# Earlier first GELUs and activation-table load in the FFN, and the gate-logit evacuation shared by the scalar and vector engines

A Trainium2 kernel in raw Bass, reviewed for correctness before it was run.

## The reference

~~~python
import numpy as np
import jax
import jax.numpy as jnp
def _softmax(x, axis=-1):
    return jax.nn.softmax(x, axis=axis)
def _gelu(x):
    return jax.nn.gelu(x, approximate=True)
def _silu(x):
    return jax.nn.silu(x)
def _sigmoid(x):
    return jax.nn.sigmoid(x)
def _layernorm(x, axis=-1, eps=1e-05):
    m = jnp.mean(x, axis=axis, keepdims=True)
    v = jnp.var(x, axis=axis, keepdims=True)
    return (x - m) / jnp.sqrt(v + eps)
def _scatter_add(tgt, idx, src, axis=0):
    return tgt.at[idx].add(src)
def _segment_sum(src, seg, n):
    return jax.ops.segment_sum(src, seg, n)
kernel_name = 'mk_gps_d1_gnn_r32_0899ed'
def setup_inputs(seed: int=0):
    np.random.seed(seed)
    _w = jnp.asarray
    def _rec_inputs():
        import jax
        import jax.numpy as jnp
        _gk = jax.random.key(seed)
        x = -8.776e-05 + 1 * jax.random.normal(jax.random.fold_in(_gk, 1), (625, 256), jnp.float32)
        src = jax.random.randint(jax.random.fold_in(_gk, 2), (20000,), 0, 625, jnp.int32)
        dst = jax.random.randint(jax.random.fold_in(_gk, 3), (20000,), 0, 625, jnp.int32)
        _o = jnp.argsort(dst, stable=True)
        src = src[_o]
        dst = dst[_o]
        return (x, src, dst)
    x, src, dst = _rec_inputs()
    def _L0_gnn_setup():
        import jax, jax.numpy as jnp
        import numpy as np
        N_NODES = 625
        key = jax.random.key(seed)
        k1, k2, k3, k4 = jax.random.split(key, 4)
        d = 256
        E = 10000
        x = jax.random.normal(k1, (N_NODES, d), dtype=jnp.float32)
        edge_index = jax.random.randint(k2, (2, E), 0, N_NODES, dtype=jnp.int64)
        limit = float(np.sqrt(6.0 / (d + d)))
        W_l = jax.random.uniform(k3, (d, d), dtype=jnp.float32, minval=-limit, maxval=limit)
        W_r = jax.random.uniform(k4, (d, d), dtype=jnp.float32, minval=-limit, maxval=limit)
        b_r = jnp.zeros((d,), dtype=jnp.float32)
        return {'x': x, 'edge_index': edge_index, 'W_l': W_l, 'W_r': W_r, 'b_r': b_r}
    _L0_gnn_all = _L0_gnn_setup()
    _L0_gnn_in = {k: v for k, v in _L0_gnn_all.items() if k in ('W_l', 'W_r', 'b_r')}
    del _L0_gnn_all
    def _L0_mix_setup():
        import jax, jax.numpy as jnp
        import numpy as np
        A, Bc, Cc = (0.5, 1.0, 1.0)
        H = 8
        EPS = 1e-12
        def _normalize(t):
            n = jnp.linalg.norm(t, axis=-1, keepdims=True)
            return t / jnp.maximum(n, EPS)
        key = jax.random.key(seed)
        ks = jax.random.split(key, 5)
        B, N, C = (8, 64, 256)
        D = C // H
        x = jax.random.normal(ks[0], (B, N, C), dtype=jnp.float32)
        Wqkv = jax.random.normal(ks[1], (3 * H * D, C), dtype=jnp.float32) * 0.02
        bqkv = jnp.zeros((3 * H * D,), dtype=jnp.float32)
        Wproj = jax.random.normal(ks[2], (C, H * D), dtype=jnp.float32) * 0.02
        bproj = jnp.zeros((C,), dtype=jnp.float32)
        temperature = jnp.ones((1, H, 1, 1), dtype=jnp.float32)
        return {'x': x, 'Wqkv': Wqkv, 'bqkv': bqkv, 'Wproj': Wproj, 'bproj': bproj, 'temperature': temperature}
    _L0_mix_all = _L0_mix_setup()
    _L0_mix_in = {k: v for k, v in _L0_mix_all.items() if k in ('Wqkv', 'bqkv', 'Wproj', 'bproj', 'temperature')}
    del _L0_mix_all
    def _L0_ffn_setup():
        import jax, jax.numpy as jnp
        import numpy as np
        C = 256
        HID = 1024
        E = 8
        TEMP = 1.0
        key = jax.random.key(seed)
        ks = jax.random.split(key, 7)
        x = jax.random.normal(ks[0], (8, 512, C), dtype=jnp.float32)
        W1 = jax.random.normal(ks[1], (C, HID), dtype=jnp.float32) * 0.02
        b1 = jnp.zeros((HID,), dtype=jnp.float32)
        Wg = jax.random.normal(ks[2], (HID, E), dtype=jnp.float32) * 0.02
        bg = jnp.zeros((E,), dtype=jnp.float32)
        Wd = jax.random.normal(ks[3], (E, HID, C), dtype=jnp.float32) * 0.02
        bd = jnp.zeros((E, C), dtype=jnp.float32)
        return {'x': x, 'W1': W1, 'b1': b1, 'Wg': Wg, 'bg': bg, 'Wd': Wd, 'bd': bd}
    _L0_ffn_all = _L0_ffn_setup()
    _L0_ffn_in = {k: v for k, v in _L0_ffn_all.items() if k in ('W1', 'b1', 'Wg', 'bg', 'Wd', 'bd')}
    del _L0_ffn_all
    return {'x': x, 'src': src, 'dst': dst, 'L0_gnn_W_l': _L0_gnn_in['W_l'], 'L0_gnn_W_r': _L0_gnn_in['W_r'], 'L0_gnn_b_r': _L0_gnn_in['b_r'], 'L0_mix_Wqkv': _L0_mix_in['Wqkv'], 'L0_mix_bqkv': _L0_mix_in['bqkv'], 'L0_mix_Wproj': _L0_mix_in['Wproj'], 'L0_mix_bproj': _L0_mix_in['bproj'], 'L0_mix_temperature': _L0_mix_in['temperature'], 'L0_ffn_W1': _L0_ffn_in['W1'], 'L0_ffn_b1': _L0_ffn_in['b1'], 'L0_ffn_Wg': _L0_ffn_in['Wg'], 'L0_ffn_bg': _L0_ffn_in['bg'], 'L0_ffn_Wd': _L0_ffn_in['Wd'], 'L0_ffn_bd': _L0_ffn_in['bd']}
def reference(x, src, dst, L0_gnn_W_l, L0_gnn_W_r, L0_gnn_b_r, L0_mix_Wqkv, L0_mix_bqkv, L0_mix_Wproj, L0_mix_bproj, L0_mix_temperature, L0_ffn_W1, L0_ffn_b1, L0_ffn_Wg, L0_ffn_bg, L0_ffn_Wd, L0_ffn_bd):
    import jax
    import jax.numpy as jnp
    def _L0_gnn_ref(x, edge_index, W_l, W_r, b_r):
        import jax, jax.numpy as jnp
        import numpy as np
        N_NODES = 625
        src, dst = (edge_index[0], edge_index[1])
        messages = x[src]
        sums = jax.ops.segment_sum(messages, dst, num_segments=N_NODES)
        counts = jax.ops.segment_sum(jnp.ones_like(dst, dtype=x.dtype), dst, num_segments=N_NODES)
        aggr = sums / jnp.maximum(counts, 1.0)[:, None]
        out = aggr @ W_l.T + x @ W_r.T + b_r
        return out
    def _L0_mix_ref(x, Wqkv, bqkv, Wproj, bproj, temperature):
        import jax, jax.numpy as jnp
        import numpy as np
        A, Bc, Cc = (0.5, 1.0, 1.0)
        H = 8
        EPS = 1e-12
        def _normalize(t):
            n = jnp.linalg.norm(t, axis=-1, keepdims=True)
            return t / jnp.maximum(n, EPS)
        B, N, C = x.shape
        D = C // H
        scale = float(D) ** 0.25
        qkv = (x @ Wqkv.T + bqkv).reshape(B, N, 3, H, D)
        qkv = jnp.transpose(qkv, (2, 0, 3, 1, 4))
        q, k, v = (qkv[0], qkv[1], qkv[2])
        q = q * scale
        v1 = jnp.concatenate([jnp.ones((B, H, N, 1), dtype=v.dtype), v], axis=-1)
        qn = _normalize(q) * (scale * temperature)
        kn = _normalize(k) * scale
        vN = v1 / N
        kv_mod = jnp.einsum('bhni,bhnj,bhne->bhije', kn, kn, vN)
        kv = jnp.einsum('bhnd,bhne->bhde', kn, vN)
        vsum = jnp.sum(vN, axis=-2)[:, :, None, :]
        y = A * jnp.einsum('bhni,bhnj,bhije->bhne', qn, qn, kv_mod) + scale ** 2 * Bc * jnp.einsum('bhnd,bhde->bhne', qn, kv) + scale ** 4 * Cc * vsum
        y_norm, y = (y[..., :1], y[..., 1:])
        y = y / y_norm
        out = jnp.transpose(y, (0, 2, 1, 3)).reshape(B, N, H * D)
        return out @ Wproj.T + bproj
    def _L0_ffn_ref(x, W1, b1, Wg, bg, Wd, bd):
        import jax, jax.numpy as jnp
        import numpy as np
        C = 256
        HID = 1024
        E = 8
        TEMP = 1.0
        orig_shape = x.shape
        xf = x.reshape(-1, orig_shape[-1])
        H = jax.nn.gelu(xf @ W1 + b1, approximate=False)
        probs = jax.nn.softmax((H @ Wg + bg) / TEMP, axis=-1)
        assign = jnp.argmax(probs, axis=-1)
        out = jnp.zeros_like(xf)
        for e in range(Wd.shape[0]):
            y = H @ Wd[e] + bd[e]
            sel = (assign == e)[:, None]
            out = out + jnp.where(sel, probs[:, e:e + 1] * y, 0.0)
        return out.reshape(orig_shape)
    edge_index = jnp.stack([src, dst])
    xn = _layernorm(x, axis=-1)
    x = x + _L0_gnn_ref(xn, edge_index, L0_gnn_W_l, L0_gnn_W_r, L0_gnn_b_r) + _L0_mix_ref(xn[None], L0_mix_Wqkv, L0_mix_bqkv, L0_mix_Wproj, L0_mix_bproj, L0_mix_temperature)[0]
    x = x + _L0_ffn_ref(_layernorm(x, axis=-1)[None], L0_ffn_W1, L0_ffn_b1, L0_ffn_Wg, L0_ffn_bg, L0_ffn_Wd, L0_ffn_bd)[0]
    return x
_drawn_inputs = setup_inputs
def setup_inputs(seed=0):
    import zlib
    import numpy as np
    out = dict(_drawn_inputs(seed))
    spreads = {'L0_gnn_b_r': (0.0, 0.1),
     'L0_mix_bqkv': (0.0, 0.384),
     'L0_mix_bproj': (0.0, 0.1),
     'L0_mix_temperature': (1.0, 0.6),
     'L0_ffn_b1': (0.0, 0.793),
     'L0_ffn_bg': (0.0, 0.542),
     'L0_ffn_bd': (0.0, 0.8)}
    factors = {'L0_mix_Wqkv': 8.0,
     'L0_mix_Wproj': 2.706,
     'L0_ffn_W1': 3.789,
     'L0_ffn_Wg': 4.095,
     'L0_ffn_Wd': 4.634}
    for name, (base, spread) in spreads.items():
        noise = np.random.default_rng([zlib.crc32(name.encode()), seed]).standard_normal(out[name].shape)
        drawn = base * np.exp(spread * noise) if base else spread * noise
        out[name] = jnp.asarray(drawn.astype(out[name].dtype))
    for name, factor in factors.items():
        out[name] = (out[name] * factor).astype(out[name].dtype)
    return out
~~~

## The kernel before

This version passed the check below.

Parts that the change does not touch are left out, as marked.

~~~python
from contextlib import ExitStack
import concourse.bass as bass
from concourse import mybir
F32 = mybir.dt.float32
F16 = mybir.dt.float16
BF16 = mybir.dt.bfloat16
I32 = mybir.dt.int32
U32 = mybir.dt.uint32
ALU = mybir.AluOpType
ACT = mybir.ActivationFunctionType
AX = mybir.AxisListType
P = 128
LN_EPS = 1e-5
NORM_EPS = 1e-12
def gps_layer(nc, x, edges, w_qkv, b_qk, b_v, w_lr, b_r, w_proj, b_proj, temp,
              w1, b1, wg, bg, wd, bd, rows_sorted, out):
    N, C = out.shape
    TP = 125
    T = N // TP
    KC = C // P
    NCH = edges.shape[2]
    GC = 5
    NG = NCH // GC
    OHB = 7
    OHW = TP * (T - 1) + P
    H = temp.shape[1]
    D = C // H
    HG = P // D
    SC2 = float(D) ** 0.5
    SC = SC2 ** 0.5
    HID = w1.shape[2]
    KH = HID // P
    E = bg.shape[0]
    HALF = [(0, (N + 1) // 2), ((N + 1) // 2, N)]
    HW = HALF[0][1]
    BANK = 512
    SPLIT = [(0, BANK), (BANK, N)]
    EB = 4
    EVEN = 112
    assert EB <= T
    assert N == T * TP and NG * GC == NCH and H == 2 * HG
    with ExitStack() as ctx:
        def sb(name, shape, dt=F32):
            return ctx.enter_context(nc.sbuf_tensor(name, shape, dt))
        def sem(name):
            return ctx.enter_context(nc.semaphore(name))
        ps = ctx.enter_context(nc.psum_tensor("ps", [P, 8, BANK], F32))
# ... lines 48 to 67 left out
        WD = E * KH * C
        OH = OHB * 2 * GC * OHW // 2
        BIG = 2 * KH * N
# ... lines 71 to 98 left out
        QB = P + 1
# ... lines 100 to 102 left out
        ge = at_sb[0:TP, 2 * T * C:2 * T * C + (T - 1) * NCH // 2].bitcast(BF16).rearrange("p (k g j) -> p k g j", k=T - 1, j=GC)
        hT = big[:, 0:KH * N].rearrange("p (k n) -> p k n", k=KH)
        hT_step = big[:, KH * N:KH * N + EB * KH * TP].rearrange("p (b k n) -> p b k n", b=EB, k=KH)
        qkT = big[:, BIG - 6 * N:BIG - 2 * N]
# ... lines 107 to 109 left out
        RW = C + rows_sorted.shape[1]
        row = sb("row", [TP, T, RW])
        RK = rows_sorted.shape[1]
# ... lines 113 to 129 left out
        MA = sb("MA", [P, 2, P])
# ... lines 131 to 135 left out
        NGB = 4
# ... lines 137 to 140 left out
        PW = N + N % 2
        lgT = yT_sb[:, 0:N]
        perm = at_sb[0:TP, 0:T * PW // 2].bitcast(BF16).rearrange("p (t n) -> p t n", t=T)
        xs = qk_sb[0:TP, 0:3 * T * C // 2].bitcast(BF16).rearrange("p (i t c) -> p i t c", i=3, t=T)
        A = at_sb[0:TP, :].rearrange("p (t n) -> p t n", t=T)
        AT = big[0:TP, 0:T * N].rearrange("p (s n) -> p s n", s=T)
# ... lines 147 to 164 left out
        STEPS = T + E - 1
# ... lines 166 to 177 left out
        in_bias = sem("in_bias")
        in_wproj = sem("in_wproj")
        in_w1 = sem("in_w1")
        in_gate = sem("in_gate")
        in_wd = sem("in_wd")
        in_bd = sem("in_bd")
        zeros_ready = sem("zeros_ready")
        ids_ready = sem("ids_ready")
        ident_ready = sem("ident_ready")
        ranks_ready = sem("ranks_ready")
        consts_ready = sem("consts_ready")
        node_ready = sem("node_ready")
        pool_chain = sem("pool_chain")
        dve_chain = sem("dve_chain")
        flag_rows = sem("flag_rows")
        flag_sum = sem("flag_sum")
        flags_ready = sem("flags_ready")
        oh_ready = sem("oh_ready")
        steps_ready = sem("steps_ready")
        wg_zero = sem("wg_zero")
        AT_ps = sem("AT_ps")
        AT_copied_a = sem("AT_copied_a")
        AT_copied_v = sem("AT_copied_v")
        lgT_ps = sem("lgT_ps")
        lgT_copied = sem("lgT_copied")
        sq_ready = sem("sq_ready")
        var2_ready = sem("var2_ready")
        std2_ready = sem("std2_ready")
        xn2_ready = sem("xn2_ready")
        x2T_ps = sem("x2T_ps")
        x2T_ready = sem("x2T_ready")
        xs_ready = sem("xs_ready")
        perm_ready = sem("perm_ready")
        oh_free = sem("oh_free")
        var_ready = sem("var_ready")
        std_ready = sem("std_ready")
        xn_ready = sem("xn_ready")
        scales_ready = sem("scales_ready")
        A_done = sem("A_done")
        A_copied_a = sem("A_copied_a")
        A_copied_v = sem("A_copied_v")
        A_ready = sem("A_ready")
        b7_full = sem("b7_full")
        b7_free = sem("b7_free")
        half_ready = sem("half_ready")
        sums_ready = sem("sums_ready")
        xT_ps = sem("xT_ps")
        xT_copied = sem("xT_copied")
        qkv_ps = sem("qkv_ps")
# ... lines 227 to 249 left out
        x2_ready = sem("x2_ready")
        f_ps = sem("f_ps")
        h_ready = sem("h_ready")
        lg_ps = sem("lg_ps")
# ... lines 254 to 266 left out
        AW = TP + 1
        TW = (T - 1) * TP
        def a_last(t):
            return ps[:, 5 + t // 4, P * (t % 4):P * (t % 4) + AW]
        def sum_parts():
            for t in range(T):
# ... lines 273 to 275 left out
        def at_block(s, t):
            return ps[0:TP, s, TP * t:TP * (t + 1)] if t < 4 else ps[0:TP, 5 + s // 4, TP * (s % 4):TP * (s % 4 + 1)]
        def at_parts():
            for s in range(T):
# ... lines 280 to 282 left out
        def act_steps(g):
            return 3
        QKV_BANKS = (7, 4, 5, 6)
        JOB_M = 0
        JOB_QKT = JOB_M + 1
        JOB_U = JOB_QKT + T
        JOB_N = JOB_U + 4
        JOBS = JOB_N + 4
        FIRST = 3
        halves = [(hg, hf) for hg in range(2) for hf in range(2)]
        def groups_past(job):
            return [g for g in (OHB + 2 * job, OHB + 2 * job + 1) if g < NG]
        def x_bank(j):
            return ps[:, 4 + j, :]
        def x2T_bank(t):
            return ps[:, (4, 5, 6, 3, 4)[t], 0:KC * TP].rearrange("p (c n) -> p c n", c=KC)
        RP_BANKS = ((0, 7), (2, 1))
        LGT_PARTS = ((0, 2 * TP), (2 * TP, N))
        ACT_AT = (0, 1, 2, 4)
        EARLY_SPLIT = ((0, TW), (TW, N))
        def f_at(again, k):
            return 2 * BANK * ((k + 1 - again) % 2)
        FIRST_PARTS = ((0, KH // 2), (KH // 2, KH - 1), (KH - 1, KH))
        units = [(hg, hf, m, pr) for hg in range(2) for hf in range(2) for m in range(T) for pr in range(2)]
        SLOTS = 3
        block = ctx.enter_context(nc.Block())
        @block.sync
        def _(sp):
# ... lines 311 to 320 left out
            sp.dma_start(w1_sb[:, :, :], w1).then_inc(in_w1, 16)
            sp.dma_start(b1_sb[:, :], b1).then_inc(in_gate, 16)
            sp.wait_ge(wg_zero, 1)
            sp.dma_start(wg_sb[:, :, 0:E], wg).then_inc(in_gate, 16)
            sp.dma_start(bg_col[0:E, :], bg).then_inc(in_gate, 16)
            sp.wait_ge(A_ready, T + 1)
            for e in range(E):
# ... lines 328 to 335 left out
        def _(pool):
# ... lines 337 to 380 left out
            step(nc.gpsimd.tensor_tensor(two_code[:, :], two_code[:, :], last, ALU.mult))
            step(nc.gpsimd.tensor_tensor(more_code[:, :], more_code[:, :], first, ALU.add))
            step(nc.gpsimd.tensor_tensor(two_code[:, :], two_code[:, :], more_code[:, :], ALU.add))
            step(nc.gpsimd.tensor_tensor(between[:, :, :], tile_of[:, :, :], first[:, None, :].broadcast_to([1, T, NG]),
                                         ALU.subtract))
# ... lines 386 to 393 left out
            pool.wait_ge(in_bias, 48)
            step(nc.gpsimd.tensor_tensor(br_sb[:, :], br_sb[:, :], bproj_sb[:, :], ALU.add))
            for t in range(T):
                ins = nc.gpsimd.tensor_tensor(xb[:, t, :], x_sb[:, t, :], br_sb[:, :], ALU.add)
            ins.then_inc(xb_ready, 1)
            nc.gpsimd.iota(node, pattern=[[TP, T]], base=0, channel_multiplier=1,
# ... lines 400 to 411 left out
        def _(act):
            act.dma_start(x_all[:, :, :], x).then_inc(in_x, 16)
            act.wait_ge(root_ready, 1)
            nc.scalar.activation(root[:, :], root[:, :], ACT.Sqrt)
            def step_rows(g, first, last):
                for j in range(first, last):
                    ins = nc.scalar.activation(oh[:, g % OHB, 0, j, :], ids_m1[:, :], ACT.Sign,
                                               bias=half_src[:, g * GC + j:g * GC + j + 1])
                return ins
            def fill(g):
                if g >= OHB:
                    act.wait_ge(oh_free, g - OHB + 1)
                step_rows(g, 0, act_steps(g)).then_inc(steps_ready, 1)
            def fill_past(job):
                for g in groups_past(job):
                    fill(g)
            def square(t):
                act.wait_ge(qk_ready, t + 1)
                nc.scalar.activation(sq[:, t, :].rearrange("p (b c) -> p b c", b=4), qk[:, t, :, 0:P], ACT.Square
                                     ).then_inc(sq_ready, 1)
            act.wait_ge(ids_ready, 1)
            act.wait_ge(half_ready, 1)
            step_rows(0, 0, 2)
            act.wait_ge(var_ready, 1)
            nc.scalar.activation(rstd[:, :], rstd[:, :], ACT.Sqrt).then_inc(std_ready, 1)
            step_rows(0, 2, act_steps(0)).then_inc(steps_ready, 1)
            for j in range(3):
                own = slice(2 * TP * j, min(2 * TP * (j + 1), N))
                act.wait_ge(xT_ps, j + 1)
                nc.scalar.copy(xnT[:, :, own], x_bank(j)[:, 0:KC * (own.stop - own.start)].rearrange(
                    "p (c n) -> p c n", c=KC)).then_inc(xT_copied, 1)
# ... lines 443 to 445 left out
            for t in range(T):
                act.wait_ge(qkv_ps, T + t + 1)
                nc.scalar.copy(vz[:, t, 0:2 * C], ps[0:TP, QKV_BANKS[(T + t) % 4], :]).then_inc(vz_ready, 1)
                if t == 0:
                    act.wait_ge(sums_ready, 1)
                    nc.scalar.activation(nrm[:, :, 0, :], nrm[:, :, 0, :], ACT.Sqrt, scale=SC2)
                    nc.scalar.activation(nrm[:, :, 1, :], nrm[:, :, 1, :], ACT.Sqrt).then_inc(std_ready, 1)
            fill(T + 1)
            fill_past(JOB_M)
            for j in range(T):
                act.wait_ge(b7_full, JOB_QKT + j + 1)
                nc.scalar.copy(qkT[:, 4 * TP * j:4 * TP * (j + 1)], ps[:, 7, 0:4 * TP]).then_inc(b7_free, 1)
                fill_past(JOB_QKT + j)
            for j in range(4):
                fill_past(JOB_U + j)
            act.wait_ge(consts_ready, 1)
            for j, (hg, hf) in enumerate(halves):
                lo, hi = HALF[hf]
                act.wait_ge(b7_full, JOB_N + j + 1)
                nc.scalar.activation(rn[:, hg, lo:hi], ps[:, 7, 0:hi - lo], ACT.Identity, bias=base_col[:, :]
                                     ).then_inc(b7_free, 1)
                fill_past(JOB_N + j)
            act.wait_ge(A_done, 1)
            for n, (sums, banks) in enumerate(sum_parts()):
                if n % 2 == 0:
                    nc.scalar.copy(sums, banks).then_inc(A_copied_a, 1)
            for u, (hg, hf, m, pr) in enumerate(units):
                lo, hi = HALF[hf]
                w = hi - lo
                act.wait_ge(s_ps, u // 2 + 1)
                if u >= NGB:
                    act.wait_ge(g_used, (u - NGB) // 2 + 1)
                b = 2 * (u % SLOTS)
                nc.scalar.activation(gsq[:, u % NGB, :, 0:w], ps[0:TP, b:b + 2, 0:w], ACT.Square,
                                     bias=sc2_col[0:TP, :]).then_inc(g_ready, 1)
            for n, (counts, blocks) in enumerate(at_parts()):
                if n in ACT_AT:
                    act.wait_ge(AT_ps, min(n + 1, T))
                    nc.scalar.copy(counts, blocks).then_inc(AT_copied_a, 1)
            def root_of(t):
                act.wait_ge(var2_ready, t + 1)
                nc.scalar.activation(rstd[:, t:t + 1], rstd[:, t:t + 1], ACT.Sqrt).then_inc(std2_ready, 1)
            def x2T_copy(t):
                act.wait_ge(x2T_ps, t + 1)
                nc.scalar.copy(x2nT[:, :, TP * t:TP * (t + 1)], x2T_bank(t)).then_inc(x2T_ready, 1)
            root_of(0)
            root_of(1)
            for t in range(2, T):
                x2T_copy(t - 2)
                root_of(t)
            x2T_copy(T - 2)
            x2T_copy(T - 1)
            act.wait_ge(in_gate, 48)
            def hidden(again):
                for k in range(KH):
                    act.wait_ge(f_ps, again * KH + k + 1)
                    at = f_at(again, k)
                    if not again and k < 2:
                        for n, (lo, hi) in enumerate(EARLY_SPLIT):
                            ins = nc.scalar.activation(hT[:, k, lo:hi], psf[:, at + BANK * n:at + BANK * n + hi - lo],
                                                       ACT.Gelu, bias=b1_sb[:, k:k + 1])
                    else:
                        ins = nc.scalar.activation(hT[:, k, :], psf[:, at:at + N], ACT.Gelu, bias=b1_sb[:, k:k + 1])
                    ins.then_inc(h_ready, 1)
            hidden(0)
            act.wait_ge(ex_in, 1)
            nc.scalar.activation(ex[:, :, :], lg[:, :, :], ACT.Exp).then_inc(ex_ready, 1)
            for c in range(KC):
                act.wait_ge(xsT_ps, c + 1)
                nc.scalar.copy(x2nT[:, c, :], psf[:, 1024 * c:1024 * c + N]).then_inc(xsT_ready, 1)
            hidden(1)
            act.wait_ge(stair_ready, 1)
            act.wait_ge(h_ready, 2 * KH)
            for n in range(EB, STEPS):
                first = act.value_load(stair[0:1, 1, n:n + 1], max_val=(T - 1) * TP)
                act.wait_ge(e_ps, n - EB + 1)
                nc.scalar.copy(hT_step[:, n % EB, :, :], hT[:, :, bass.ds(first, TP)]).then_inc(hT_staged, 1)
        @block.vector
        def _(dve):
            made = [0]
            def step(ins):
                made[0] += 1
                ins.then_inc(dve_chain, 1)
                dve.wait_ge(dve_chain, made[0])
            nc.vector.memset(root[:, :], 1.0).then_inc(root_ready, 1)
            step(nc.vector.memset(sc2_col[:, :], SC2))
            step(nc.vector.memset(bg_col[:, :], 0.0))
            nc.vector.memset(wg_sb[:, :, :], 0.0).then_inc(wg_zero, 1)
            dve.wait_ge(in_e, 16)
            nc.vector.tensor_copy(src_f[:, :], src_i[:, :])
            step(nc.vector.tensor_copy(dst_f[:, :], dst_i[:, :]))
            nc.vector.tensor_scalar(half_src[:, :], src_f[:, :], -1.0, 0.5, ALU.mult, ALU.add).then_inc(half_ready, 1)
            dve.wait_ge(in_x, 16)
            for t in range(T):
# ... lines 540 to 543 left out
            step(ins)
            nc.vector.tensor_scalar(rstd[:, :], mv[:, :, 1], LN_EPS, None, ALU.add).then_inc(var_ready, 1)
            for k in range(1, T):
                ins = nc.vector.tensor_scalar(ge[:, k - 1].rearrange("p g j -> p (g j)"), dst_f[:, :], float(TP * k), None,
# ... lines 548 to 569 left out
            def biased(t):
                dve.wait_ge(qkv_ps, t + 1)
                nc.vector.tensor_tensor(qk[:, t, :, 0:P], ps[0:TP, QKV_BANKS[t % 4], :].rearrange("p (b c) -> p b c", b=4),
                                        bqk_sb[:, :].rearrange("p (b c) -> p b c", b=4), ALU.add).then_inc(qk_ready, 1)
            def head_sums(t):
                dve.wait_ge(sq_ready, t + 1)
                return nc.vector.tensor_reduce(nrm[:, t].rearrange("p w h -> p (w h)"),
                                               sq[:, t, :].rearrange("p (h d) -> p h d", d=D), AX.X, ALU.add)
            fill(0)
            dve.wait_ge(in_bqk, 16)
# ... lines 580 to 618 left out
            for j in range(T):
                fill_past(JOB_QKT + j)
            for j, (hg, hf) in enumerate(halves):
                lo, hi = HALF[hf]
                dve.wait_ge(b7_full, JOB_U + j + 1)
                nc.vector.scalar_tensor_tensor(uq[:, hg, lo:hi], ps[:, 7, 0:hi - lo], ks[:, hg:hg + 1],
                                               qT[:, hg, lo:hi], ALU.add, ALU.mult).then_inc(b7_free, 1)
                fill_past(JOB_U + j)
            for j in range(4):
                fill_past(JOB_N + j)
            dve.wait_ge(A_done, 1)
            for n, (sums, banks) in enumerate(sum_parts()):
                if n % 2:
                    nc.vector.tensor_copy(sums, banks).then_inc(A_copied_v, 1)
# ... lines 633 to 648 left out
            for k in range(4):
                hg, (lo, hi) = k // 2, HALF[k % 2]
                dve.wait_ge(g_used, T * (k + 1))
                nc.vector.scalar_tensor_tensor(yT[:, hg, lo:hi], ps[:, 6 + k % 2, 0:hi - lo], vs[:, hg:hg + 1],
                                               rn[:, hg, lo:hi], ALU.add, ALU.mult).then_inc(y_left, 1)
                dve.wait_ge(y_left, k + 1)
                nc.vector.tensor_scalar(yT[:, hg, lo:hi], yT[:, hg, lo:hi], bv_sb[:, hg:hg + 1], None, ALU.add
                                        ).then_inc(y_ready, 1)
                if k == 0:
                    step(nc.vector.reciprocal(rn[:, 1, :], rn[:, 1, :]))
            for n, (counts, blocks) in enumerate(at_parts()):
                if n not in ACT_AT:
                    dve.wait_ge(AT_ps, min(n + 1, T))
                    nc.vector.tensor_copy(counts, blocks).then_inc(AT_copied_v, 1)
            dve.wait_ge(xb_ready, 1)
            for t in range(T):
                a, rest = (ps[0:TP, b, :] for b in RP_BANKS[t % 2])
                dve.wait_ge(rest_ps, t + 1)
                step(nc.vector.tensor_tensor(xb[:, t, :], xb[:, t, :], rest[:, 0:C], ALU.add))
                dve.wait_ge(rp_ps, t + 1)
                nc.vector.scalar_tensor_tensor(x2[:, t, :], a[:, 0:C], cnt[:, t:t + 1], xb[:, t, :],
                                               ALU.mult, ALU.add).then_inc(x2_ready, 1)
                dve.wait_ge(x2_ready, t + 1)
                step(nc.vector.bn_stats(bn[:, t, :], x2[:, t, :]))
                step(nc.vector.bn_aggr(mv[:, t, :], bn[:, t, :]))
                nc.vector.tensor_scalar(rstd[:, t:t + 1], mv[:, t, 1:2], LN_EPS, None, ALU.add).then_inc(var2_ready, 1)
                dve.wait_ge(std2_ready, t + 1)
                step(nc.vector.reciprocal(rstd[:, t:t + 1], rstd[:, t:t + 1]))
                nc.vector.tensor_scalar(x2n[:, t, :], x2[:, t, :], mv[:, t, 0:1], rstd[:, t:t + 1],
                                        ALU.subtract, ALU.mult).then_inc(xn2_ready, 1)
            dve.wait_ge(xn2_ready, T)
            step(nc.vector.tensor_copy(xs[:, 0], x2n))
            step(nc.vector.tensor_tensor(v[:, :, :], x2n, xs[:, 0], ALU.subtract))
            step(nc.vector.tensor_copy(xs[:, 1], v[:, :, :]))
            step(nc.vector.tensor_tensor(v[:, :, :], v[:, :, :], xs[:, 1], ALU.subtract))
            nc.vector.tensor_copy(xs[:, 2], v[:, :, :]).then_inc(xs_ready, 1)
            step(nc.vector.tensor_reduce(part_sum[:, :], ident[:, :].rearrange("p (j d) -> p d j", d=D)[:, 0:E, :],
                                         AX.X, ALU.add))
            dve.wait_ge(in_gate, 48)
            dve.wait_ge(lgT_ps, 1)
            for lo, hi in LGT_PARTS:
                nc.vector.tensor_scalar(lgT[:, lo:hi], psf[:, 4 * BANK + lo:4 * BANK + hi], bg_col[:, :], None, ALU.add
                                        ).then_inc(lgT_copied, 1)
            dve.wait_ge(lg_ps, 1)
            lg_ps_all = ps[0:TP, 6, 0:T * E].rearrange("p (t e) -> p t e", e=E)
            step(nc.vector.tensor_reduce(mx[:, :], lg_ps_all, AX.X, ALU.max))
            mxb = mx[:, :, None].broadcast_to([TP, T, E])
            nc.vector.tensor_tensor(lg[:, :, :], lg_ps_all, mxb, ALU.subtract).then_inc(ex_in, 1)
            dve.wait_ge(ex_in, 1)
            step(nc.vector.scalar_tensor_tensor(eq[:, :, :], lg[:, :, :], 0.0,
                                                erank[:, None, :].broadcast_to([TP, T, E]),
                                                ALU.is_equal, ALU.mult))
            step(nc.vector.tensor_reduce(rk[:, :], eq[:, :, :], AX.X, ALU.max))
            nc.vector.tensor_tensor(eq[:, :, :], eq[:, :, :], rk[:, :, None].broadcast_to([TP, T, E]),
                                    ALU.is_equal).then_inc(rank_in, 1)
            dve.wait_ge(rank_in, 1)
            dve.wait_ge(ex_ready, 1)
            step(nc.vector.tensor_reduce(se[:, :], ex[:, :, :], AX.X, ALU.add))
            step(nc.vector.reciprocal(se[:, :], se[:, :]))
            nc.vector.tensor_tensor(selp, eq[:, :, :], se[:, :, None].broadcast_to([TP, T, E]), ALU.mult)
            dve.wait_ge(rank_ps, 1)
            pre = ps[0:TP, 5, 0:T * E].rearrange("p (t e) -> p e t", e=E)
            step(nc.vector.tensor_copy(tot[:, 1:E * T + 1].rearrange("p (e t) -> p e t", e=E),
                                       ps[0:TP, 7, 0:T * E].rearrange("p (t e) -> p e t", e=E)))
            step(nc.vector.tensor_tensor_scan(ahead[:, :, :].rearrange("p e t -> p (e t)"), ones_c[0:TP, 0:T * E],
                                              tot[:, 0:E * T], 0.0, ALU.mult, ALU.add))
            step(nc.vector.tensor_tensor(at_e[:, :, :], ahead[:, :, :], pre, ALU.add))
            step(nc.vector.tensor_tensor(at_e[:, :, :], at_e[:, :, :], eq[:, :, :].rearrange("p t e -> p e t"),
                                         ALU.mult))
            step(nc.vector.tensor_reduce(pos_f[:, :], at_e[:, :, :].rearrange("p e t -> p t e"), AX.X, ALU.add))
            nc.vector.tensor_copy(pos[:, :], pos_f[:, :]).then_inc(pos_ready, 1)
            for t in range(T):
                nc.vector.tensor_scalar(perm[:, t, :], node_ids[:, 0:PW], pos_f[:, t:t + 1], None, ALU.is_equal
                                        ).then_inc(perm_ready, 1)
            step(nc.vector.tensor_tensor(past[:, :, :], ahead[0:1, 1:E, 0:1].broadcast_to([1, E - 1, T - 1]),
                                         thr[0:1, None, 1:T].broadcast_to([1, E - 1, T - 1]), ALU.is_gt))
            step(nc.vector.tensor_reduce(end_at[:, :], past[:, :, :], AX.X, ALU.add))
            step(nc.vector.tensor_tensor(end_at[:, :], end_at[:, :], erank[0:1, 0:E - 1], ALU.subtract))
            step(nc.vector.tensor_tensor(ended[:, :, :], step_m[:, :, None].broadcast_to([1, STEPS, E - 1]),
                                         end_at[:, None, :].broadcast_to([1, STEPS, E - 1]), ALU.is_gt))
            step(nc.vector.tensor_reduce(stair_e[:, :], ended[:, :, :], AX.X, ALU.add))
            step(nc.vector.scalar_tensor_tensor(stair_t[:, :], step_m[:, :], float(E), stair_e[:, :],
                                                ALU.add, ALU.subtract))
            nc.vector.tensor_copy(stair_f[:, 0, :], stair_e[:, :])
            nc.vector.tensor_scalar(stair_f[:, 1, :], stair_t[:, :], float(TP), None, ALU.mult)
            nc.vector.tensor_scalar(stair_f[:, 4, :], stair_e[:, :], float(C), None, ALU.mult)
            step(nc.vector.tensor_scalar(stair_f[:, 2, :], stair_t[:, :], float(RW), float(C), ALU.mult, ALU.add))
            step(nc.vector.scalar_tensor_tensor(stair_f[:, 3, :], stair_f[:, 2, :], float(C), stair_e[:, :],
                                                ALU.add, ALU.add))
            nc.vector.tensor_copy(stair[:, :, :], stair_f[:, :, :]).then_inc(stair_ready, 1)
            dve.wait_ge(stair_ready, 1)
            firsts = [dve.value_load(stair[0:1, 1, n:n + 1], max_val=(T - 1) * TP) for n in range(EB)]
            for k0, k1 in FIRST_PARTS:
                dve.wait_ge(h_ready, KH + k1)
                for n, first in enumerate(firsts):
                    nc.vector.tensor_copy(hT_step[:, n, k0:k1, :], hT[:, k0:k1, bass.ds(first, TP)]
                                          ).then_inc(first_staged, 1)
            dve.wait_ge(rows_back, 32)
# ... lines 747 to 749 left out
            for n in range(STEPS):
# ... lines 751 to 757 left out
                step(nc.vector.scalar_tensor_tensor(tile_x2, bd_all[:, bass.ds(at_bd, C)], tile_prob, tile_x2,
                                                    ALU.mult, ALU.add))
                dve.wait_ge(e_ps, n + 1)
                nc.vector.scalar_tensor_tensor(tile_x2, ps[0:TP, 4 + n % EB, 0:C], tile_prob, tile_x2,
                                               ALU.mult, ALU.add).then_inc(acc_ready, 1)
        @block.tensor
        def _(pe):
# ... lines 765 to 771 left out
            for j in range(3):
                first, last = 2 * j, min(2 * j + 2, T)
                pe.wait_ge(xn_ready, last)
                for c in range(KC):
                    for t in range(first, last):
                        at = TP * (c * (last - first) + t - first)
                        ins = nc.tensor.transpose(x_bank(j)[:, at:at + TP], xn[:, t, P * c:P * (c + 1)],
                                                  ident[0:TP, 0:TP])
                ins.then_inc(xT_ps, 1)
# ... lines 781 to 800 left out
            for t in range(T):
                if t < 4:
                    pe.wait_ge(qk_ready, t + 2)
                else:
                    pe.wait_ge(vz_ready, 1)
                projected(T + t, t, [(0, C, wqkv_sb[:, :, 2 * C:3 * C]), (C, 2 * C, wlr_sb[:, :, 0:C])])
# ... lines 807 to 867 left out
            for j in range(T):
                pe.wait_ge(b7_free, JOB_QKT + j)
                transposed_qk(j)
                groups_to(JOB_QKT + j)
            for j, (hg, hf) in enumerate(halves):
                lo, hi = HALF[hf]
                pe.wait_ge(b7_free, JOB_U + j)
                mm(ps[:, 7, 0:hi - lo], MA[:, hg, :], qT[:, hg, lo:hi], start=True, stop=True).then_inc(b7_full, 1)
                groups_to(JOB_U + j)
            for j, (hg, hf) in enumerate(halves):
                lo, hi = HALF[hf]
                pe.wait_ge(b7_free, JOB_N + j)
# ... lines 880 to 941 left out
            for s in range(T):
                for t in range(T):
                    ins = nc.tensor.transpose(at_block(s, t), A[:, t, TP * s:TP * (s + 1)], ident[0:TP, 0:TP])
                ins.then_inc(AT_ps, 1)
            def x2_transposed(t):
                pe.wait_ge(xn2_ready, t + 1)
                if t >= 4:
# ... lines 949 to 954 left out
            for t in range(T):
                if t >= 2:
                    pe.wait_ge(x2_ready, t - 1)
                own = slice(TP * t, TP * (t + 1))
                b, b2 = RP_BANKS[t % 2]
                for c in range(KC):
                    mm(ps[0:TP, b2, 0:C], xnT[:, c, own], wlr_sb[:, c, C:2 * C], start=(c == 0), stop=False)
                for c in range(KC):
                    ins = mm(ps[0:TP, b2, 0:C], yT[:, c, own], wproj_sb[:, c, :], start=False, stop=(c == KC - 1))
                ins.then_inc(rest_ps, 1)
                if t == 0:
                    pe.wait_ge(AT_copied_a, 4)
                    pe.wait_ge(AT_copied_v, 3)
                    pe.wait_ge(A_ready, T + 1)
                for s in range(T):
                    ins = mm(ps[0:TP, b, 0:C], AT[:, s, own], z[:, s, :], start=(s == 0), stop=(s == T - 1))
                ins.then_inc(rp_ps, 1)
                if t >= 2:
                    x2_transposed(t - 2)
            x2_transposed(T - 2)
            def first_hidden(k, part):
                lo, hi = EARLY_SPLIT[part]
                at = f_at(0, k) + BANK * part
                for c in range(KC):
                    ins = mm(psf[:, at:at + hi - lo], w1_sb[:, c, P * k:P * (k + 1)], x2nT[:, c, lo:hi],
                             start=(c == 0), stop=(c == KC - 1))
                if part:
                    ins.then_inc(f_ps, 1)
            def kept_busy(n):
                for _ in range(n):
                    mm(ps[:, 3, :], zeros[:, 0:P], zeros[:, :], start=True, stop=True)
            def hidden(again):
                for k in range(KH):
                    at = f_at(again, k)
                    if k >= 2:
                        pe.wait_ge(h_ready, again * KH + k - 1)
                    if not again and k < 2:
                        first_hidden(k, 1)
                        continue
                    if again and k == 0:
                        for c in range(KC):
                            pe.wait_ge(xsT_ready, c + 1)
                            for lo, hi in SPLIT:
                                ins = mm(psf[:, at + lo:at + hi], w1_sb[:, c, 0:P], x2nT[:, c, lo:hi],
                                         start=(c == 0), stop=(c == KC - 1), skip_group_check=True)
                        ins.then_inc(f_ps, 1)
                        continue
                    if not again and k == KH // 2 + 2:
                        gate(0)
                    for lo, hi in SPLIT:
                        for c in range(KC):
                            ins = mm(psf[:, at + lo:at + hi],
                                     w1_sb[:, c, P * k:P * (k + 1)], x2nT[:, c, lo:hi],
                                     start=(c == 0), stop=(c == KC - 1))
                    ins.then_inc(f_ps, 1)
            def gate(half):
                pe.wait_ge(h_ready, 4 * (half + 1))
                for lo, hi in SPLIT:
                    for i in range(4):
                        k = 4 * half + i
                        ins = mm(psf[D * i:D * (i + 1), 4 * BANK + lo:4 * BANK + hi], wg_sb[:, k, :], hT[:, k, lo:hi],
                                 start=(half == 0), stop=(half == 1), tile_position=(0, D * i),
                                 skip_group_check=True)
                if half:
                    ins.then_inc(lgT_ps, 1)
            pe.wait_ge(in_w1, 16)
            pe.wait_ge(in_gate, 48)
            pe.wait_ge(x2T_ready, T - 1)
            first_hidden(0, 0)
            pe.wait_ge(x2_ready, T)
            first_hidden(1, 0)
            x2_transposed(T - 1)
            pe.wait_ge(x2T_ready, T)
            hidden(0)
            gate(1)
            kept_busy(2)
            for t in range(T):
                pe.wait_ge(lgT_copied, 1 if t < 2 else 2)
                ins = mm(ps[0:TP, 6, E * t:E * (t + 1)], lgT[:, TP * t:TP * (t + 1)], part_sum[:, :],
                         start=True, stop=True)
            ins.then_inc(lg_ps, 1)
            kept_busy(4)
            pe.wait_ge(rank_in, 1)
            sel = eq[:, :, :].rearrange("p t e -> p (t e)")
            mm(ps[0:TP, 5, 0:T * E], tri_b[:, :], sel, start=True, stop=True)
            mm(ps[0:TP, 7, 0:T * E], ones_b[:, :], sel, start=True, stop=True).then_inc(rank_ps, 1)
            kept_busy(6)
            pe.wait_ge(xs_ready, 1)
            for c in range(KC):
                for lo, hi in SPLIT:
                    for n in range(3 * T):
                        if c == 0 and lo == 0 and n < T:
                            pe.wait_ge(perm_ready, n + 1)
                        ins = mm(psf[:, 1024 * c + lo:1024 * c + hi], xs[:, n // T, n % T, P * c:P * (c + 1)],
                                 perm[:, n % T, lo:hi], start=(n == 0), stop=(n == 3 * T - 1))
                ins.then_inc(xsT_ps, 1)
            hidden(1)
            pe.wait_ge(in_wd, 16 * E)
            pe.wait_ge(stair_ready, 1)
            for n in range(STEPS):
                e = pe.value_load(stair[0:1, 0, n:n + 1], max_val=E - 1)
                if n >= EB:
                    pe.wait_ge(hT_staged, n - EB + 1)
                    pe.wait_ge(acc_ready, n - EB + 1)
                for k in range(KH):
                    if n < EB:
                        for part, (k0, _) in enumerate(FIRST_PARTS):
                            if k == k0:
                                pe.wait_ge(first_staged, EB * part + n + 1)
                    ins = mm(ps[0:TP, 4 + n % EB, 0:C], hT_step[:, n % EB, k, :],
                             wd_sb[:, bass.ds(e, 1), k, :], start=(k == 0), stop=(k == KH - 1))
                ins.then_inc(e_ps, 1)
_OUT = (625, 256)
def kernel(**inputs):
# ... lines 1069 to 1072 left out
    def rows(w, k):
        return np.ascontiguousarray(w.reshape(k, 128, -1).transpose(1, 0, 2))
    def partitions(rows_of_tiles):
        return np.concatenate([rows_of_tiles, np.zeros((3,) + rows_of_tiles.shape[1:], rows_of_tiles.dtype)])
    tp = 125
    arrays = {
# ... lines 1079 to 1096 left out
    args = [nc.dram_tensor(f"in_{n}", v.shape, mybir.dt.from_np(v.dtype), kind="ExternalInput").ap()
            for n, v in arrays.items()]
    out = nc.dram_tensor("out_0", _OUT, F32, kind="ExternalOutput").ap()
    rows_sorted = nc.dram_tensor("rows_sorted", (625, 265), F32, kind="Internal").ap()
    gps_layer(nc, *args, rows_sorted, out)
    r = run_bass_kernel_spmd(nc, [{f"in_{n}": v for n, v in arrays.items()}], core_ids=[0])
    return r.results[0]["out_0"]
~~~

## The change

The change shortens the critical path from the second layer norm into the FFN. ScalarE finishes the last square root, loads the Gelu table with a dummy activation on `root`, and runs the first 500 columns of hidden blocks 0 and 1 as soon as a new semaphore `f_early` announces them. TensorE issues the last `x2n` transpose before the second early block. The gate logits then leave PSUM through both engines: VectorE takes `LGT_PARTS[0]` and ScalarE takes `LGT_PARTS[1]`, each with its own semaphore.

~~~diff
--- before.py
+++ after.py
@@ -198,9 +198,11 @@
         AT_ps = sem("AT_ps")
         AT_copied_a = sem("AT_copied_a")
         AT_copied_v = sem("AT_copied_v")
         lgT_ps = sem("lgT_ps")
-        lgT_copied = sem("lgT_copied")
+        lgT_copied_a = sem("lgT_copied_a")
+        lgT_copied_v = sem("lgT_copied_v")
+        f_early = sem("f_early")
         sq_ready = sem("sq_ready")
         var2_ready = sem("var2_ready")
         std2_ready = sem("std2_ready")
         xn2_ready = sem("xn2_ready")
@@ -489,26 +491,39 @@
                 act.wait_ge(x2T_ps, t + 1)
                 nc.scalar.copy(x2nT[:, :, TP * t:TP * (t + 1)], x2T_bank(t)).then_inc(x2T_ready, 1)
             root_of(0)
             root_of(1)
-            for t in range(2, T):
+            for t in range(2, T - 1):
                 x2T_copy(t - 2)
                 root_of(t)
+            x2T_copy(T - 3)
             x2T_copy(T - 2)
+            root_of(T - 1)
+            nc.scalar.activation(root[:, :], root[:, :], ACT.Gelu)
+            act.wait_ge(in_gate, 48)
+            def first_gelu(k, part):
+                lo, hi = EARLY_SPLIT[part]
+                at = f_at(0, k) + BANK * part
+                return nc.scalar.activation(hT[:, k, lo:hi], psf[:, at:at + hi - lo], ACT.Gelu, bias=b1_sb[:, k:k + 1])
+            act.wait_ge(f_early, 1)
+            first_gelu(0, 0)
             x2T_copy(T - 1)
-            act.wait_ge(in_gate, 48)
+            act.wait_ge(f_early, 2)
+            first_gelu(1, 0)
             def hidden(again):
                 for k in range(KH):
                     act.wait_ge(f_ps, again * KH + k + 1)
                     at = f_at(again, k)
                     if not again and k < 2:
-                        for n, (lo, hi) in enumerate(EARLY_SPLIT):
-                            ins = nc.scalar.activation(hT[:, k, lo:hi], psf[:, at + BANK * n:at + BANK * n + hi - lo],
-                                                       ACT.Gelu, bias=b1_sb[:, k:k + 1])
+                        ins = first_gelu(k, 1)
                     else:
                         ins = nc.scalar.activation(hT[:, k, :], psf[:, at:at + N], ACT.Gelu, bias=b1_sb[:, k:k + 1])
                     ins.then_inc(h_ready, 1)
             hidden(0)
+            lo, hi = LGT_PARTS[1]
+            act.wait_ge(lgT_ps, 1)
+            nc.scalar.activation(lgT[:, lo:hi], psf[:, 4 * BANK + lo:4 * BANK + hi], ACT.Identity, bias=bg_col[:, :]
+                                 ).then_inc(lgT_copied_a, 1)
             act.wait_ge(ex_in, 1)
             nc.scalar.activation(ex[:, :, :], lg[:, :, :], ACT.Exp).then_inc(ex_ready, 1)
             for c in range(KC):
                 act.wait_ge(xsT_ps, c + 1)
@@ -685,11 +700,11 @@
             step(nc.vector.tensor_reduce(part_sum[:, :], ident[:, :].rearrange("p (j d) -> p d j", d=D)[:, 0:E, :],
                                          AX.X, ALU.add))
             dve.wait_ge(in_gate, 48)
             dve.wait_ge(lgT_ps, 1)
-            for lo, hi in LGT_PARTS:
-                nc.vector.tensor_scalar(lgT[:, lo:hi], psf[:, 4 * BANK + lo:4 * BANK + hi], bg_col[:, :], None, ALU.add
-                                        ).then_inc(lgT_copied, 1)
+            lo, hi = LGT_PARTS[0]
+            nc.vector.tensor_scalar(lgT[:, lo:hi], psf[:, 4 * BANK + lo:4 * BANK + hi], bg_col[:, :], None, ALU.add
+                                    ).then_inc(lgT_copied_v, 1)
             dve.wait_ge(lg_ps, 1)
             lg_ps_all = ps[0:TP, 6, 0:T * E].rearrange("p (t e) -> p t e", e=E)
             step(nc.vector.tensor_reduce(mx[:, :], lg_ps_all, AX.X, ALU.max))
             mxb = mx[:, :, None].broadcast_to([TP, T, E])
@@ -977,10 +992,9 @@
                 at = f_at(0, k) + BANK * part
                 for c in range(KC):
                     ins = mm(psf[:, at:at + hi - lo], w1_sb[:, c, P * k:P * (k + 1)], x2nT[:, c, lo:hi],
                              start=(c == 0), stop=(c == KC - 1))
-                if part:
-                    ins.then_inc(f_ps, 1)
+                ins.then_inc(f_ps if part else f_early, 1)
             def kept_busy(n):
                 for _ in range(n):
                     mm(ps[:, 3, :], zeros[:, 0:P], zeros[:, :], start=True, stop=True)
             def hidden(again):
@@ -1020,17 +1034,20 @@
             pe.wait_ge(in_w1, 16)
             pe.wait_ge(in_gate, 48)
             pe.wait_ge(x2T_ready, T - 1)
             first_hidden(0, 0)
+            x2_transposed(T - 1)
             pe.wait_ge(x2_ready, T)
             first_hidden(1, 0)
-            x2_transposed(T - 1)
             pe.wait_ge(x2T_ready, T)
             hidden(0)
             gate(1)
             kept_busy(2)
             for t in range(T):
-                pe.wait_ge(lgT_copied, 1 if t < 2 else 2)
+                if t == 0:
+                    pe.wait_ge(lgT_copied_v, 1)
+                if t == 2:
+                    pe.wait_ge(lgT_copied_a, 1)
                 ins = mm(ps[0:TP, 6, E * t:E * (t + 1)], lgT[:, TP * t:TP * (t + 1)], part_sum[:, :],
                          start=True, stop=True)
             ins.then_inc(lg_ps, 1)
             kept_busy(4)
~~~

## The check

The check is the build for the chip, then a run in the instruction-level simulator with its race detector on. The run must end, and the outputs must be finite and agree with the reference within bounds. The ways it can end:

A. it passes
B. a data race: two accesses to the same memory (SBUF, PSUM or DRAM) that nothing orders, a PSUM bank conflict among them
C. a semaphore race: a wait that different increments can meet, or an increment or clear that is not ordered with a wait and can change what the wait sees
D. deadlock or hang: instructions wait on each other for ever, whether the build finds the cycle, the simulator stops, or the run times out
E. NaN or inf turns up in an output or on the way
F. wrong values: finite, but they differ from the reference by more than the check allows
G. a read of memory that was never written or still holds another tile's data, or an access out of bounds
H. the build refuses the kernel: no space, an operand or instruction that the hardware rules do not allow, or a check of the builder such as low-precision accumulation
I. the chip stops the program with an error

## The review, before the run

**Least trusted: the split evacuation of the gate logits.**
- `gate` writes `psf` from `4 * BANK`: columns 0..511 lie in bank 4 and 512..624 in bank 5. `LGT_PARTS` is `((0, 250), (250, 625))`.
- VectorE therefore reads bank 4, columns 0..249. ScalarE reads bank 4, columns 250..511, then bank 5, columns 0..112. Both reads cover all 128 partitions, so every quadrant of bank 4 is shared.
- Both engines wait only for `lgT_ps >= 1`. `lgT_copied_v` and `lgT_copied_a` go to TensorE alone, so nothing orders the two reads.
- They will also coincide in time. `gate(1)` waits for `h_ready` 8, so ScalarE has finished its GELUs and sits at the wait. VectorE has only the short `xs` split and `part_sum` before its own.
- The columns and the `lgT` destinations are disjoint, so no byte conflicts. The Trainium skill's "PSUM — Partial Sum Buffer" page nevertheless counts two engines on one bank and quadrant as a collision, including a ScalarE read against a VectorE read of disjoint columns.
- Before the change VectorE did both parts, so the boundary at 250 was harmless. The visible ScalarE/VectorE split of the AT copies goes by bank: ScalarE takes 0, 1, 2, 4 and VectorE takes 3, 5, 6. The passing version therefore gives no evidence that a shared bank is tolerated. A boundary at 512 would be clean.

**Deadlock.**
- `x2T_copy(3)` now precedes `root_of(4)`. It needs `x2T_ps` 4, hence `xn2_ready` 4, hence only `std2_ready` 4 from `root_of(3)`, which is issued earlier.
- `root_of(4)` releases VectorE's last trip.
- `f_early` 1 needs `x2T_ready` 4, already given by `x2T_copy(3)`.
- `x2_transposed(4)` needs `xn2_ready` 5. The later `x2T_copy(4)` then meets `x2T_ps` 5. `f_early` 2 needs `x2_ready` 5. No cycle.

**Counts.**
- `f_early` gets 2 increments for waits of 1 and 2.
- `f_ps` still gets one increment per hidden block, from part 1 for k = 0 and 1.
- `h_ready` still gets 8 per pass.
- `lgT_copied_v` and `lgT_copied_a` get one each. TensorE waits at t = 0 (columns 0..249) and t = 2 (from 250), which matches the parts.

**PSUM reuse elsewhere.**
- The first early block uses bank 2. VectorE's last read of it, at t = 3, precedes `xn2_ready` 4, and `x2T_ready` 4 carries that order.
- The second uses bank 0, still behind `pe.wait_ge(x2_ready, T)`.
- The part-1 blocks use banks 3 and 1, so TensorE does not write a bank that an early GELU is reading.
- The moved `x2_transposed(4)` writes bank 4, whose old reader `x2T_copy(0)` is long done.
- Block k = 2 reuses banks 2 and 3 after `h_ready` 1. That increment comes after both early GELUs in ScalarE order, so their missing increments do no harm.
- Bank 5 is rewritten for the ranks only after TensorE has seen `lgT_copied_a`.

**SBUF reuse.**
- `hT` overlays `AT` in `big`. The last `AT` read is TensorE's t = 4 product, before `first_hidden(0, 0)` in program order, so `f_early` 1 covers it.
- `var2_ready` 5 also orders the early GELU after VectorE's reads of `xb` and bank 7.
- `x2T_copy(4)` writes columns 500..624 while the early matmuls read 0..499.
- `lgT` overlays `yT_sb`, whose reads precede `lgT_ps`.

**Dummy activation.** `root` holds 1.0 after the old Sqrt, so Gelu gives a finite value. The two writes are ordered through later ScalarE increments and the waits that depend on them.

**Numerics and operands.** `ACT.Identity` with `bias=bg_col` computes the same fp32 sum as the VectorE add. `bg_col` is cleared before `wg_zero`, loaded by DMA afterwards, and covered by `in_gate` 48. Identity with a column bias is already used for `rn`.

Every suspicion closes except the shared read of bank 4. The remaining doubt is whether the detector reports two readers of one bank.

Chances: A 0.32, B 0.61, C 0.01, D 0.02, E 0.01, F 0.01, G 0.01, H 0.005, I 0.005.

Forecast: B

## The result

The version failed with a data race.

~~~text
PsumBankConflict: PSUM bank conflict (core 0): Activation READ(ps) and the earlier DVE READ(ps) both use PSUM bank 4, partitions 0-31, and nothing orders them: the earlier instruction is DVE instruction #349 and engine Activation is only synchronized with DVE instructions through #342. Two engines may not access one 2048-byte PSUM bank within the same 32-partition quadrant at the same time, reads included and whether or not their bytes overlap (here partitions 0-127 on DVE and 0-127 on Activation): the bank is one single-ported RAM per partition and the hardware does not arbitrate. On trn2 the NEFF runs to completion and NRT reports TRAINIUM_NC_ERROR_TYPE_PSUM_COLLISION (NRT_EXEC_COMPLETED_WITH_ERR, code 1004), a colliding read can return corrupted data and a colliding Activation or DVE write is mostly dropped; measured for every pairing of a PE write, an Activation read or write and a DVE read or write in one block, clean across quadrants and across banks. Order the two with a semaphore wait, or put them on different banks. (neuron-cc's scheduler fences such pairs, in a pass concourse does not run; Tile serializes the accesses to each PSUM bank.)
Prior Instruction I-1179 : DVE TensorScalarPtr wait:S[lgT_ps]>=1 out=[dt.float32@yT_sb_set:[[1290, 128], [1, 250]]] in=[dt.float32@ps_set+2048:[[4096, 128], [1, 250]], dt.float32@bg_col_set:[[1, 128], [1, 1]]] op0=AluOpType.add reverse0=False op1=AluOpType.bypass reverse1=False apply_transpose=False is_tensor_scalar_addr=False is_scalar_tensor_tensor=False is_tensor_tensor_scan=False negate_second_output=False  update:S[lgT_copied_v]++1
Current Instruction I-546 : ACT Activation wait:S[lgT_ps]>=1 out=[dt.float32@yT_sb_set+250:[[1290, 128], [1, 375]]] in=[dt.float32@ps_set+2298:[[4096, 128], [1, 375]], dt.float32@bg_col_set:[[1, 128], [1, 1]], 1, 0] func=ActivationFunctionType.Identity  update:S[lgT_copied_a]++1
~~~

## The repair

A later version passed the same check. Against the failing version:

~~~diff
--- before.py
+++ after.py
@@ -293,19 +293,22 @@
         FIRST = 3
         halves = [(hg, hf) for hg in range(2) for hf in range(2)]
         def groups_past(job):
             return [g for g in (OHB + 2 * job, OHB + 2 * job + 1) if g < NG]
         def x_bank(j):
             return ps[:, 4 + j, :]
         def x2T_bank(t):
             return ps[:, (4, 5, 6, 3, 4)[t], 0:KC * TP].rearrange("p (c n) -> p c n", c=KC)
         RP_BANKS = ((0, 7), (2, 1))
-        LGT_PARTS = ((0, 2 * TP), (2 * TP, N))
+        LGT_PARTS = ((0, 3 * TP), (3 * TP, N))
+        def lgT_bank(part):
+            lo, hi = LGT_PARTS[part]
+            return ps[:, 4 + part, 0:hi - lo]
         ACT_AT = (0, 1, 2, 4)
         EARLY_SPLIT = ((0, TW), (TW, N))
         def f_at(again, k):
             return 2 * BANK * ((k + 1 - again) % 2)
         FIRST_PARTS = ((0, KH // 2), (KH // 2, KH - 1), (KH - 1, KH))
         units = [(hg, hf, m, pr) for hg in range(2) for hf in range(2) for m in range(T) for pr in range(2)]
         SLOTS = 3
         block = ctx.enter_context(nc.Block())
         @block.sync
@@ -515,19 +518,19 @@
                     at = f_at(again, k)
                     if not again and k < 2:
                         ins = first_gelu(k, 1)
                     else:
                         ins = nc.scalar.activation(hT[:, k, :], psf[:, at:at + N], ACT.Gelu, bias=b1_sb[:, k:k + 1])
                     ins.then_inc(h_ready, 1)
             hidden(0)
             lo, hi = LGT_PARTS[1]
             act.wait_ge(lgT_ps, 1)
-            nc.scalar.activation(lgT[:, lo:hi], psf[:, 4 * BANK + lo:4 * BANK + hi], ACT.Identity, bias=bg_col[:, :]
+            nc.scalar.activation(lgT[:, lo:hi], lgT_bank(1), ACT.Identity, bias=bg_col[:, :]
                                  ).then_inc(lgT_copied_a, 1)
             act.wait_ge(ex_in, 1)
             nc.scalar.activation(ex[:, :, :], lg[:, :, :], ACT.Exp).then_inc(ex_ready, 1)
             for c in range(KC):
                 act.wait_ge(xsT_ps, c + 1)
                 nc.scalar.copy(x2nT[:, c, :], psf[:, 1024 * c:1024 * c + N]).then_inc(xsT_ready, 1)
             hidden(1)
             act.wait_ge(stair_ready, 1)
             act.wait_ge(h_ready, 2 * KH)
@@ -696,19 +699,19 @@
             step(nc.vector.tensor_tensor(v[:, :, :], x2n, xs[:, 0], ALU.subtract))
             step(nc.vector.tensor_copy(xs[:, 1], v[:, :, :]))
             step(nc.vector.tensor_tensor(v[:, :, :], v[:, :, :], xs[:, 1], ALU.subtract))
             nc.vector.tensor_copy(xs[:, 2], v[:, :, :]).then_inc(xs_ready, 1)
             step(nc.vector.tensor_reduce(part_sum[:, :], ident[:, :].rearrange("p (j d) -> p d j", d=D)[:, 0:E, :],
                                          AX.X, ALU.add))
             dve.wait_ge(in_gate, 48)
             dve.wait_ge(lgT_ps, 1)
             lo, hi = LGT_PARTS[0]
-            nc.vector.tensor_scalar(lgT[:, lo:hi], psf[:, 4 * BANK + lo:4 * BANK + hi], bg_col[:, :], None, ALU.add
+            nc.vector.tensor_scalar(lgT[:, lo:hi], lgT_bank(0), bg_col[:, :], None, ALU.add
                                     ).then_inc(lgT_copied_v, 1)
             dve.wait_ge(lg_ps, 1)
             lg_ps_all = ps[0:TP, 6, 0:T * E].rearrange("p (t e) -> p t e", e=E)
             step(nc.vector.tensor_reduce(mx[:, :], lg_ps_all, AX.X, ALU.max))
             mxb = mx[:, :, None].broadcast_to([TP, T, E])
             nc.vector.tensor_tensor(lg[:, :, :], lg_ps_all, mxb, ALU.subtract).then_inc(ex_in, 1)
             dve.wait_ge(ex_in, 1)
             step(nc.vector.scalar_tensor_tensor(eq[:, :, :], lg[:, :, :], 0.0,
                                                 erank[:, None, :].broadcast_to([TP, T, E]),
@@ -1017,41 +1020,41 @@
                         gate(0)
                     for lo, hi in SPLIT:
                         for c in range(KC):
                             ins = mm(psf[:, at + lo:at + hi],
                                      w1_sb[:, c, P * k:P * (k + 1)], x2nT[:, c, lo:hi],
                                      start=(c == 0), stop=(c == KC - 1))
                     ins.then_inc(f_ps, 1)
             def gate(half):
                 pe.wait_ge(h_ready, 4 * (half + 1))
-                for lo, hi in SPLIT:
+                for part, (lo, hi) in enumerate(LGT_PARTS):
                     for i in range(4):
                         k = 4 * half + i
-                        ins = mm(psf[D * i:D * (i + 1), 4 * BANK + lo:4 * BANK + hi], wg_sb[:, k, :], hT[:, k, lo:hi],
+                        ins = mm(ps[D * i:D * (i + 1), 4 + part, 0:hi - lo], wg_sb[:, k, :], hT[:, k, lo:hi],
                                  start=(half == 0), stop=(half == 1), tile_position=(0, D * i),
                                  skip_group_check=True)
                 if half:
                     ins.then_inc(lgT_ps, 1)
             pe.wait_ge(in_w1, 16)
             pe.wait_ge(in_gate, 48)
             pe.wait_ge(x2T_ready, T - 1)
             first_hidden(0, 0)
             x2_transposed(T - 1)
             pe.wait_ge(x2_ready, T)
             first_hidden(1, 0)
             pe.wait_ge(x2T_ready, T)
             hidden(0)
             gate(1)
             kept_busy(2)
             for t in range(T):
                 if t == 0:
                     pe.wait_ge(lgT_copied_v, 1)
-                if t == 2:
+                if t == 3:
                     pe.wait_ge(lgT_copied_a, 1)
                 ins = mm(ps[0:TP, 6, E * t:E * (t + 1)], lgT[:, TP * t:TP * (t + 1)], part_sum[:, :],
                          start=True, stop=True)
             ins.then_inc(lg_ps, 1)
             kept_busy(4)
             pe.wait_ge(rank_in, 1)
             sel = eq[:, :, :].rearrange("p t e -> p (t e)")
             mm(ps[0:TP, 5, 0:T * E], tri_b[:, :], sel, start=True, stop=True)
             mm(ps[0:TP, 7, 0:T * E], ones_b[:, :], sel, start=True, stop=True).then_inc(rank_ps, 1)
~~~

## Which parts matter

Each of these was run through the same check:

- the repair without its part at lines 705 to 705 (from `nc.vector.tensor_scalar(lgT[:, lo:hi], psf[:, 4 * BANK + lo:4 * BANK +`) of the failing version: passed the check
- the repair without its part at lines 1048 to 1048 (from `if t == 2:`) of the failing version: passed the check
- the repair without its part at lines 1026 to 1029 (from `for lo, hi in SPLIT:`) of the failing version: gave wrong values ("output 0 (625, 256): relative error 6.405e-01 (under 2e-2 is asked for); farthest at (375, 19): -1.836014986038208 for 11.546116828918457")
- only the part of the repair at lines 302 to 302 (from `LGT_PARTS = ((0, 2 * TP), (2 * TP, N))`) of the failing version: failed with a data race, as before
- only the part of the repair at lines 1026 to 1029 (from `for lo, hi in SPLIT:`) of the failing version: failed with a data race, as before
- only the part of the repair at lines 1048 to 1048 (from `if t == 2:`) of the failing version: failed with a data race, as before

## Why

The fault is in two reads of one PSUM bank. TensorE's `gate` still writes the gate logits contiguously from `4 * BANK`, so node columns 0..511 lie in bank 4 and 512..624 in bank 5. With `LGT_PARTS = ((0, 2 * TP), (2 * TP, N))` the two readers meet at column 250:

- VectorE's `nc.vector.tensor_scalar(lgT[:, lo:hi], ...)` reads bank 4, columns 0..249. The message gives this as `ps_set+2048`, count 250.
- ScalarE's `ACT.Identity` activation reads from `ps_set+2298`, count 375. Since 2298 = 2048 + 250, it covers bank 4, columns 250..511, and then bank 5, columns 0..112.

Both cover 128 partitions, so they share every quadrant of bank 4. The message names the first, partitions 0-31.

Each instruction waits only for `lgT_ps` to reach 1. Their increments, `lgT_copied_v` and `lgT_copied_a`, are waited on by TensorE alone. The tool says ScalarE is synchronized with VectorE through #342, while the read is #349. That fits a count of the code. ScalarE's last tie to VectorE runs through `x2T_ps` 5 and `xn2_ready` 5, the last `x2n` write. After that write VectorE issues five instructions of the `xs` split, the `part_sum` reduction and then this read, which is seven. The count assumes that waits have no numbers of their own.

Before the change VectorE read both parts in its own program order, so the boundary did not matter.

The repair gives each reader its own bank. Three parts work together:

- The part at line 302 moves the boundary to 375 and defines `lgT_bank`. Alone it still raced: ScalarE would read flat columns 375..624, of which 375..511 are in bank 4.
- ScalarE's read becomes `lgT_bank(1)`, which is bank 5, columns 0..249. No run isolates this part.
- `gate` iterates over `LGT_PARTS` and writes `4 + part`, so node 375 starts at bank 5, column 0. Alone it still raced, because ScalarE's old address stays in bank 4.

Without the `gate` part the version gave wrong values, farthest at (375, 19). There `gate` still puts node 512 at bank 5, column 0, so ScalarE gives node 375 the logits of node 512. Columns 113..249 hold older data: `x2T_bank(1)` had filled exactly columns 0..249 of that bank, so the values stay finite. That run was not reported as a race, which agrees with the bank separation being the cure. The race is removed, not hidden.

Two parts are not needed. VectorE's `lgT_bank(0)` names the same addresses as the old expression, and the repair passed without it. `if t == 3:` only delays the wait on `lgT_copied_a`; the wait at t = 2 is stricter, and the repair passed without the change.

The value 375 itself is not shown to be necessary. `LGT_PARTS = ((0, BANK), (BANK, N))` alone would follow the old `gate` layout, with VectorE in bank 4, ScalarE in bank 5, and the waits at t = 0 and t = 2 sufficient. That is not run.

## On a chip

It can do harm when the two reads overlap in time: the Trainium skill's page "PSUM — Partial Sum Buffer" reports that a ScalarE read against a VectorE read of one bank and quadrant, disjoint columns included, raises `PSUM_COLLISION`, and that colliding reads mostly return wrong data. Here that could mean wrong gate logits and a run that ends with status 1004. Whether these two reads would overlap on a chip is not shown, since nothing was run on one.

## The review in hindsight

The review forecast B and put the fault where the tool found it. The deciding step was to turn flat columns into banks ("ScalarE reads bank 4, columns 250..511, then bank 5, columns 0..112") and then to note that both engines wait only for `lgT_ps` while the new semaphores go to TensorE alone. The message's offsets 2048 and 2298 confirm that arithmetic.

Two small flaws remain. The review calls the ScalarE/VectorE split of the AT copies "visible", but the body of `at_parts` is left out; the division by bank was inferred from `at_block` and `ACT_AT`. It also says the reads "will also coincide in time", which nothing shown settles; the tool needed only the missing order.

The 0.32 kept for A rested on doubt about the detector. The rule itself, reads included, was already stated on the skill page cited.

Its remark that a boundary at 512 would be clean agrees with the layout but is not run.

## What to carry to other kernels

When a PSUM evacuation that one engine did in program order is divided between ScalarE and VectorE, convert both ranges to bank numbers. Disjoint columns are not enough: a read by each engine of one bank and quadrant needs an order between the two, or a different bank or quadrant for one of them. If a read address moves, check that the matmul writes each column where it is then read; here the repair without its `gate` part gave wrong values.
